# A change to a kernel

A Trainium2 kernel in raw Bass. Each change is traced through the code before it is run; then its result is given, and at the end why.

## The inputs

From the reference program:

~~~python
kernel_name = 'mk_xattn_ffn_d2_seqx_r2_418c9f'
~~~

The reference program's inputs, by name, type and shape:

~~~text
x: float32 [8, 100, 512]
ctx_1024: float32 [8, 722, 512]
L0_xattn_q_w: float32 [512, 512]
L0_xattn_q_b: float32 [512]
L0_xattn_k_w: float32 [512, 512]
L0_xattn_k_b: float32 [512]
L0_xattn_v_w: float32 [512, 512]
L0_xattn_v_b: float32 [512]
L0_xattn_o_w: float32 [512, 512]
L0_xattn_o_b: float32 [512]
L0_ffn_gamma: float32 [512]
L0_ffn_beta: float32 [512]
L0_ffn_Wg: float32 [8, 512]
L0_ffn_bg: float32 [8]
L0_ffn_W1: float32 [8, 2048, 512]
L0_ffn_b1: float32 [8, 2048]
L0_ffn_W2: float32 [8, 512, 2048]
L0_ffn_b2: float32 [8, 512]
L1_xattn_ln_g: float32 [512]
L1_xattn_ln_b: float32 [512]
L1_xattn_Wq: float32 [512, 1024]
L1_xattn_Wkv: float32 [512, 2048]
L1_xattn_Wm: float32 [512, 1024]
L1_xattn_Wo: float32 [1024, 512]
L1_xattn_bo: float32 [512]
L1_ffn_w_router: float32 [8, 512]
L1_ffn_w_gate: float32 [8, 1024, 512]
L1_ffn_w_up: float32 [8, 1024, 512]
L1_ffn_w_down: float32 [8, 512, 1024]
L1_ffn_ln_gamma: float32 [512]
L1_ffn_ln_beta: float32 [512]
~~~

## The kernel

This version passes the check below. Parts that the changes do not touch are left out, as marked.

~~~python
from contextlib import ExitStack
import numpy as np
import concourse.bass as bass
from concourse import mybir
F32 = mybir.dt.float32
F32R = mybir.dt.float32r
I32 = mybir.dt.int32
U32 = mybir.dt.uint32
ALU = mybir.AluOpType
ACT = mybir.ActivationFunctionType
AX = mybir.AxisListType.X
B, T, D, S = 8, 100, 512, 722
DC = D // 128
W = D + 2
E = 8
# ... lines 16 to 28 left out
class Steps:
    def __init__(self, eng, sem, first=0):
        self.eng, self.sem, self.first, self.n = eng, sem, first, 0
    def note(self, ins):
        self.n += 1
        return ins.then_inc(self.sem, 1)
    def settle(self):
        self.eng.wait_ge(self.sem, self.first + self.n)
    def link(self, ins):
        self.note(ins)
# ... lines 39 to 42 left out
        self.ps = ctx.enter_context(nc.psum_tensor("banks", [128, 8, 512], F32))
# ... lines 44 to 78 left out
def bc(ap, n):
    return ap.unsqueeze(len(ap.shape)).broadcast_to(list(ap.shape) + [n])
def aggregate(k, own, st, mv, rs, var_ready, some=range(B)):
    nc = k.nc
    for b in some:
        own.note(nc.vector.bn_aggr(mv[:, b, :], st[:, b, :]))
    own.settle()
    part = slice(some[0], some[-1] + 1)
    nc.vector.tensor_scalar(rs[:, part], mv[:, part, 1], EPS, None, ALU.add).then_inc(var_ready, 1)
# ... lines 88 to 90 left out
def both_norms(k, mv, rs):
    return k.nc.vector.tensor_scalar(rs, mv[:, :, 1], 1.0 + EPS, EPS * EPS, ALU.mult, ALU.add)
def at(tile, b):
    return tile[:, bass.ds(b, 1), :].rearrange("p b d -> p (b d)")
class RouteTiles:
# ... lines 96 to 121 left out
    def best_two(self, nc, own, b, logits, chosen):
        for j in range(2):
            best, oh, x = self.k.best[:, j, b:b + 1], self.k.oh[:, j, b, :], logits if j == 0 else self.lgt[:]
            own.link(nc.vector.tensor_reduce(best, x, AX, ALU.max))
            own.link(nc.vector.scalar_tensor_tensor(out=self.t1[:], in0=x, scalar=best, in1=self.rev[:],
                                                    op0=ALU.is_equal, op1=ALU.mult))
            own.link(nc.vector.tensor_reduce(self.sm[:], self.t1[:], AX, ALU.max))
            own.link(nc.vector.tensor_scalar(oh, self.rev[:], self.sm[:], None, ALU.is_equal))
            if j == 0:
                own.link(nc.vector.scalar_tensor_tensor(out=self.lgt[:], in0=oh, scalar=-3.0e38, in1=x,
                                                        op0=ALU.mult, op1=ALU.add))
        nc.vector.tensor_tensor(self.sel[:], self.k.oh[:, 0, b, :], self.k.oh[:, 1, b, :], ALU.add).then_inc(chosen, 1)
        nc.vector.tensor_scalar(self.neg[:], self.k.best[:, 0, b:b + 1], -1.0, None, ALU.mult).then_inc(chosen, 1)
# ... lines 135 to 139 left out
    def weights(self, nc, dve, own, b, raised, all_experts, first, second, weighed):
        dve.wait_ge(raised, b + 1)
        own.link(nc.vector.tensor_scalar(self.den[:], self.second[:], 1.0, None, ALU.add))
        if all_experts:
            own.link(nc.vector.scalar_tensor_tensor(out=self.den[:], in0=self.all[:], scalar=1e-8, in1=self.den[:],
                                                    op0=ALU.mult, op1=ALU.add))
        own.link(nc.vector.reciprocal(first, self.den[:]))
        nc.vector.tensor_tensor(second, first, self.second[:], ALU.mult).then_inc(weighed, 1)
    def slots(self, nc, dve, own, b, rank, count, read, slotted):
        own.note(nc.vector.tensor_tensor(self.rank[:], self.taken[:, b, :], rank, ALU.add))
        nc.vector.tensor_tensor(self.taken[:, b + 1, :], self.taken[:, b, :], count, ALU.add).then_inc(read, 1)
        own.settle()
        own.link(nc.vector.tensor_tensor(self.t2[:], self.k.oh[:, :, b, :],
                                         self.rank[:].unsqueeze(1).broadcast_to([T, 2, E]), ALU.mult))
        own.link(nc.vector.tensor_reduce(self.k.slotf[:, :, b], self.t2[:], AX, ALU.add))
        nc.vector.tensor_copy(self.k.slot[:, :, b], self.k.slotf[:, :, b]).then_inc(slotted, 1)
        dve.wait_ge(read, b + 1)
    def passes(self, nc, own):
# ... lines 158 to 160 left out
        own.link(v.tensor_scalar(npass[:], gap[:], float(CAP), 1.0, ALU.is_gt, ALU.add))
        for n in range(2, SPAN // CAP):
            own.link(v.scalar_tensor_tensor(out=npass[:], in0=gap[:], scalar=float(n * CAP), in1=npass[:],
                                            op0=ALU.is_gt, op1=ALU.add))
        own.note(v.memset(start[:, 0:1], 0.0))
        own.note(v.memset(tf[:, 0, :], 0.0))
        own.link(v.tensor_scalar(gap[:], npass[:], -float(CAP), float(SPAN), ALU.mult, ALU.add))
        for e in range(E):
            own.link(v.tensor_tensor(start[:, e + 1:e + 2], start[:, e:e + 1], npass[:, e:e + 1], ALU.add))
        own.link(v.tensor_tensor(self.passno[:], self.passno[:], start[0:1, 1:E + 1].unsqueeze(1)
                                 .broadcast_to([1, PASSES + 1, E]), ALU.is_ge))
        own.note(v.tensor_tensor(self.gaps[:], self.passno[:], gap[0:1, :].unsqueeze(1)
                                 .broadcast_to([1, PASSES + 1, E]), ALU.mult))
        own.note(v.tensor_reduce(tf[:, 0, 0:PASSES + 1], self.passno[:], AX, ALU.add))
        own.settle()
        own.note(v.tensor_reduce(self.gapsum[:], self.gaps[:], AX, ALU.add))
        own.link(v.tensor_scalar(tf[:, 0, :], tf[:, 0, :], float(E - 1), None, ALU.min))
        own.note(v.tensor_tensor(tf[:, 1, 0:PASSES + 1], tf[:, 1, 0:PASSES + 1], self.gapsum[:], ALU.add))
        own.link(v.tensor_copy(tf[:, 0, 15:16], start[0:1, E:E + 1]))
        own.note(v.tensor_copy(k.first_row[:, 0:PASSES + 1], tf[:, 1, 0:PASSES + 1]))
        own.link(v.tensor_copy(k.table[:], tf[:, 0, :]))
def front(k, ahead0):
    nc, a, ps = k.nc, k.a, k.ps
# ... lines 184 to 186 left out
    with ExitStack() as c:
        w = dict(zip("vokq", ahead0.raw))
        qb, kb, vb = (k.sb(c, f"a0_{n}b", [128, DC]) for n in "qkv")
# ... lines 190 to 194 left out
        ones = k.sb(c, "a0_ones", [128, T])
        vb_wide = k.sb(c, "a0_vb_wide", [128, DC, T])
# ... lines 197 to 215 left out
        wg = k.sb(c, "r0_wg", [128, DC, E])
        wgg, wgb = k.sb(c, "r0_wg_gamma", [128, DC, E]), k.sb(c, "r0_wg_beta", [128, DC, E])
        gam, bet = k.sb(c, "r0_gam", [128, DC]), k.sb(c, "r0_bet", [128, DC])
        bg = k.sb(c, "r0_bg", [T, E])
        lbias = k.sb(c, "r0_lbias", [T, E])
# ... lines 221 to 229 left out
        qkb_in, c_in = k.sem("a0_qkb_in"), k.sem("a0_c_in")
# ... lines 231 to 234 left out
        xnr, xt, xts = k.sem("a0_xn_ready"), k.sem("a0_x_turned"), k.sem("a0_xT_ready")
        pj, pjs = k.sem("a0_projected"), k.sem("a0_qk_ready")
        chd, cld = k.sem("a0_ctxhi_ready"), k.sem("a0_ctxlo_ready")
        whd, wld, vbw = k.sem("a0_w_hi"), k.sem("a0_w_lo"), k.sem("a0_vb_wide_ready")
# ... lines 239 to 244 left out
        g_in, wgs, lbm, lbs = k.sem("r0_w_in"), k.sem("r0_wg_scaled"), k.sem("r0_bias_product"), k.sem("r0_bias_ready")
# ... lines 246 to 261 left out
        with nc.Block() as block:
            @block.sync
            def _(sp):
# ... lines 265 to 284 left out
                sp.dma_start(vb[:], a["v_b"]).then_inc(c_in, 16)
                sp.dma_start(ob[:], a["o_b"].partition_broadcast(T)).then_inc(c_in, 16)
                sp.dma_start(wg[:], a["Wg0"].rearrange("(c p) e -> p c e", p=128)).then_inc(g_in, 16)
                sp.dma_start(gam[:], a["gam0"]).then_inc(g_in, 16)
                sp.dma_start(bet[:], a["bet0"]).then_inc(g_in, 16)
                sp.dma_start(bg[:], a["bg0"].partition_broadcast(T)).then_inc(g_in, 16)
# ... lines 291 to 331 left out
            def _(pool):
# ... lines 333 to 335 left out
                pool.memset(ones[:], 1.0).then_inc(made, 1)
# ... lines 337 to 341 left out
                                   base=0, pattern=[[-1, T]], channel_multiplier=1).then_inc(made_more, 1)
                pool.affine_select(out=r.upper[:], in_=ones[0:T, :], compare_op=ALU.is_gt, fill=0.0,
                                   base=0, pattern=[[1, T]], channel_multiplier=-1).then_inc(made_more, 1)
                def root_in(b):
                    pool.wait_ge(vin, b + 1)
                    pool.tensor_tensor(rs[:, b:b + 1], rs[:, b:b + 1], k.nhalf[:, 0:1], ALU.pow).then_inc(rin, 1)
                def add_bias(b):
                    pool.wait_ge(xnr, b + 1)
                    pool.tensor_tensor(k.x[:, b, :], k.x[:, b, :], ob[:], ALU.add).then_inc(obx, 1)
                def route_root(b):
                    pool.wait_ge(rva, b + 1)
                    pool.tensor_tensor(rrs[:, b, :], rrs[:, b, :], k.nhalf[:, 0:2], ALU.pow).then_inc(rstd, 1)
                def scatter(b):
                    pool.wait_ge(slotted, b + 1)
                    pool.wait_ge(weighed, b + 1)
                    pool.wait_ge(labelled, 2)
                    pool.wait_ge(copied, b + 1)
                    for j in range(2):
                        pool.indirect_dma_start(out=k.rows[0][:, :],
                                                out_offset=bass.IndirectOffsetOnAxis(ap=k.slot[:, j, b:b + 1], axis=0),
                                                in_=rows[:, b, :] if j == 0 else rows2[:, b % COPIES, :], in_offset=None)\
                            .then_inc(scattered[b], 16)
                for b in range(5):
                    root_in(b)
                pool.memset(zero[:], 0.0).then_inc(zmade, 1)
                pool.wait_ge(obs, 1)
                for b in range(B):
                    if b >= 1:
                        route_root(b - 1)
                    if b + 5 < B:
                        root_in(b + 5)
                    if b == 0:
                        add_bias(0)
                    if b + 1 < B:
                        add_bias(b + 1)
                    if b == 5:
                        pool.wait_ge(zeroed, 16 * len(ZERO_ROWS) + 16)
                    if b >= 5:
                        scatter(2 * (b - 5))
                        scatter(2 * (b - 5) + 1)
                route_root(B - 1)
                scatter(B - 2)
                scatter(B - 1)
                for b in range(B):
                    pool.wait_ge(scattered[b], 32)
            @block.tensor
            def _(pe):
                def split_product(bank, x, cols, w):
                    terms = [(p, q, cc) for cc in range(DC) for p, q in ((0, 0), (0, 1), (1, 0))]
                    for n, (p, q, cc) in enumerate(terms):
                        mm = nc.tensor.matmul(ps[0:T, bank, :], x[p][:, cc, cols], w[q][:, cc, :],
                                              start=n == 0, stop=n == len(terms) - 1)
                    return mm
                def turn_x(b, bank):
                    pe.wait_ge(xnr, b + 1)
                    for cc in range(DC):
                        mm = nc.tensor.transpose(ps[:, bank, T * cc:T * cc + T],
                                                 xn[b % 2][:, 128 * cc:128 * cc + 128], k.ident[0:T, 0:T])
                    mm.then_inc(xt, 1)
                def project_half(g, which, half):
                    src = xT if which == "q" else ctxT
                    if which == "q":
                        pe.wait_ge(xts, 2 * g + 2)
                    else:
                        pe.wait_ge(ctx_in[g], 32)
                    if g == 0:
                        pe.wait_ge(w_in[which], 16)
                    for mo in (2 * half, 2 * half + 1):
                        for cc in range(DC):
                            o = 2 * T * (mo % 2)
                            mm = nc.tensor.matmul(ps[:, 6 + half, o:o + 2 * T],
                                                  w[which][:, cc, 128 * mo:128 * mo + 128], src[g % 2][:, cc, :],
                                                  start=cc == 0, stop=cc == DC - 1)
                    mm.then_inc(pj, 1)
                def scores(b):
                    g, i = b // 2, b % 2
                    pe.wait_ge(pjs, 4 * g + 4)
                    if b >= 1:
                        pe.wait_ge(ts, 4 * b)
                    if b >= 2:
                        pe.wait_ge(rx, b - 1)
                    if b == 0:
                        pe.wait_ge(rounded, 2)
                        pe.wait_ge(lbs, 1)
                    cut = slice(T * i, T * i + T)
                    for q in range(4):
                        nc.tensor.matmul(ps[0:T, q, 0:4 * T], ident_r[:], mask_r[:].rearrange("p f t -> p (f t)"),
                                         start=True, stop=False)
                    for f in range(4):
                        for q in range(4):
                            rows_ = slice(HD0 * q, HD0 * q + HD0)
                            mm = nc.tensor.matmul(ps[0:T, q, T * f:T * f + T], qT[g % 2][rows_, f, cut],
                                                  kT[g % 2][rows_, f, cut], start=False, stop=f == 3)
                    mm.then_inc(s, 1)
                def values(b):
                    g, i = b // 2, b % 2
                    if b == 0:
                        pe.wait_ge(wld, 1)
                    else:
                        pe.wait_ge(yn, b)
                    pe.wait_ge(cld, g + 1)
                    split_product(4, (ch[g % 2], cl[g % 2]), slice(T * i, T * i + T), wv).then_inc(vd, 1)
                def output(b):
                    if b == 0:
                        pe.wait_ge(wld, 2)
                        pe.wait_ge(obs, 1)
                    pe.wait_ge(yl, b + 1)
                    split_product(5, (y_hi, y_lo), slice(0, T), wo).then_inc(od, 1)
                def turn_probabilities(b):
                    for q in range(4):
                        pe.wait_ge(e, 4 * b + q + 1)
                        for f in range(4):
                            mm = nc.tensor.transpose(ps[0:T, q, T * f:T * f + T],
                                                     P[:, 4 * q + f, :], k.ident[0:T, 0:T])
                        mm.then_inc(t, 1)
                def attended(b):
                    pe.wait_ge(ts, 4 * b + 4)
                    pe.wait_ge(vs, b + 1)
                    if b >= 1:
                        pe.wait_ge(os_, b)
                    else:
                        pe.wait_ge(obs, 1)
                    for f in range(4):
                        for q in range(4):
                            h = 4 * f + q
                            nc.tensor.matmul(ps[HD0 * q:HD0 * q + HD0, 4, T * f:T * f + T],
                                             v[b % 2][:, HD0 * h:HD0 * h + HD0], PT[:, 4 * q + f, :],
                                             start=True, stop=True)
                    for f in range(4):
                        for q in range(4):
                            mm = nc.tensor.matmul(ps[HD0 * q:HD0 * q + HD0, 5, T * f:T * f + T],
                                                  ones[0:T, 0:HD0], PT[:, 4 * q + f, :], start=True, stop=True)
                    mm.then_inc(ya, 1)
                def route_turn(b):
                    pe.wait_ge(rn, b + 1)
                    if turn_bank(b) == 0:
                        pe.wait_ge(ts, 4 * (b + 1) + 1)
                    else:
                        pe.wait_ge(rx, b)
                    for cc in range(DC):
                        mm = nc.tensor.transpose(ps[:, turn_bank(b), T * cc:T * cc + T], rows[:, b, 128 * cc:128 * cc + 128],
                                                 k.ident[0:T, 0:T])
                    mm.then_inc(rt, 1)
                def route_logits(b):
                    pe.wait_ge(rx, b + 1)
                    if b >= 1:
                        pe.wait_ge(rkc, b)
                    for cc in range(DC):
                        mm = nc.tensor.matmul(ps[0:T, 6, 0:E], rxT[:, cc, :], wgg[:, cc, :],
                                              start=cc == 0, stop=cc == DC - 1)
                    mm.then_inc(lg, 1)
                def route_rank(b):
                    pe.wait_ge(sel_r, 2 * b + 1)
                    nc.tensor.matmul(ps[0:T, 6, 0:E], r.upper[:], r.sel[:], start=True, stop=True)
                    nc.tensor.matmul(ps[0:T, 6, E:2 * E], ones[0:T, :], r.sel[:], start=True, stop=True).then_inc(rk, 1)
                def idle_products(n, wide):
                    for _ in range(n):
                        nc.tensor.matmul(ps[:, 7, :], wide[:, 0, 0:128], wide[:, 1, :], start=True, stop=True)
                pe.wait_ge(made_more, 3)
                turn_x(0, 4)
# ... lines 502 to 511 stand in the diff
                project_half(0, "k", 0)
                pe.wait_ge(pjs, 2)
                project_half(0, "k", 1)
                for b in range(B):
                    scores(b)
                    if block_at(b):
                        pe.wait_ge(pjs, first_half(*block_at(b)) - 1)
                        after(pe, rkc, b - 2)
                        project_half(*block_at(b), 0)
                    else:
                        after(pe, rx, b - 1)
# ... lines 523 to 531 stand in the diff
                        mm.then_inc(obm, 1)
                    if b >= 2:
                        if block_at(b):
                            pe.wait_ge(pjs, first_half(*block_at(b)) + 1)
                        route_logits(b - 2)
                    if b >= 1:
                        output(b - 1)
                    if b >= 2:
                        route_rank(b - 2)
                    if b + 3 < B:
                        pe.wait_ge(pjs, first_half(*block_at(b)))
                        turn_x(b + 3, 7)
                    turn_probabilities(b)
                    if block_at(b):
                        if b + 3 < B:
                            pe.wait_ge(xts, b + 4)
                        else:
                            pe.wait_ge(pjs, first_half(*block_at(b)))
                        project_half(*block_at(b), 1)
                    if b >= 1 and block_at(b):
                        route_turn(b - 1)
                    attended(b)
                    if not block_at(b):
                        route_turn(b - 1)
                route_logits(B - 2)
                idle_products(10, wo[0])
                output(B - 1)
                route_rank(B - 2)
                pe.wait_ge(e_hi, 1)
                idle_products(8, ahead0.hi[0])
                route_turn(B - 1)
                route_logits(B - 1)
                pe.wait_ge(rx, B)
                idle_products(5, ahead0.hi[0])
                route_rank(B - 1)
            @block.vector
            def _(dve):
                stats_own, own = Steps(dve, own_s), Steps(dve, own_r)
                def input_stats(b):
                    dve.wait_ge(x_in[b], 16)
                    stats_own.link(nc.vector.bn_stats(st[:, b, :], k.x[:, b, :]))
                    stats_own.link(nc.vector.bn_aggr(mv[:, b, :], st[:, b, :]))
                    nc.vector.tensor_scalar(rs[:, b:b + 1], mv[:, b, 1:2], EPS, None, ALU.add).then_inc(vin, 1)
                def normalise_rows(b):
                    dve.wait_ge(rin, b + 1)
                    if b >= 2:
                        dve.wait_ge(xt, b - 1)
                    nc.vector.tensor_scalar(xn[b % 2][:], k.x[:, b, :], mv[:, b, 0:1], rs[:, b:b + 1],
                                            ALU.subtract, ALU.mult).then_inc(xnr, 1)
                def projected(g, which, half):
                    if g == 0 and which == "q":
                        dve.wait_ge(qkb_in, 32)
                    dst, bias = (qT, qb) if which == "q" else (kT, kb)
                    if g >= 2:
                        dve.wait_ge(s, 2 * g - 2)
                    dve.wait_ge(pj, first_half(g, which) + half + 1)
                    m = slice(2 * half, 2 * half + 2)
                    nc.vector.tensor_tensor(dst[g % 2][:, m, :],
                                            ps[:, 6 + half, 0:4 * T].rearrange("p (m t) -> p m t", m=2),
                                            bc(bias[:, m], 2 * T), ALU.add).then_inc(pjs, 1)
                def context_low(g):
                    dve.wait_ge(chd, g + 1)
                    nc.vector.tensor_tensor(cl[g % 2][:], ctxT[g % 2][:], ch[g % 2][:].bitcast(F32), ALU.subtract)\
                        .then_inc(cld, 1)
                def weights_low(n, part, name):
                    dve.wait_ge(whd, n)
                    nc.vector.tensor_tensor(part[1][:], w[name][:], part[0][:].bitcast(F32), ALU.subtract)\
                        .then_inc(wld, 1)
                def highest(b):
                    dve.wait_ge(s, b + 1)
                    nc.vector.tensor_reduce(nmax[b % 2][:].rearrange("p (q f) -> p q f", f=4),
                                            ps[0:T, 0:4, 0:4 * T].rearrange("p q (f t) -> p q f t", f=4),
                                            AX, ALU.max, negate=True).then_inc(nm1, 1)
                    dve.wait_ge(nm1, b + 1)
                    if b >= 2:
                        dve.wait_ge(e, 4 * (b - 1))
                    nc.vector.tensor_scalar(nms[b % 2][:], nmax[b % 2][:], HD0 ** -0.5, None, ALU.mult).then_inc(nm, 1)
                def scaled(b):
                    dve.wait_ge(ya, b + 1)
                    nc.vector.reciprocal(rec[:].rearrange("p c t -> p (c t)"), ps[:, 5, 0:DC * T]).then_inc(yr, 1)
                    dve.wait_ge(yr, b + 1)
                    nc.vector.tensor_tensor(y[:].rearrange("p c t -> p (c t)"), ps[:, 4, 0:DC * T],
                                            rec[:].rearrange("p c t -> p (c t)"), ALU.mult).then_inc(yn, 1)
                    dve.wait_ge(yh, b + 1)
                    nc.vector.tensor_tensor(y_lo[:], y[:], y_hi[:].bitcast(F32), ALU.subtract).then_inc(yl, 1)
                def add_output(b):
                    xb = k.x[:, b, :]
                    dve.wait_ge(od, b + 1)
                    dve.wait_ge(obx, b + 1)
                    nc.vector.tensor_tensor(xb, xb, ps[0:T, 5, :], ALU.add).then_inc(os_, 1)
                    dve.wait_ge(os_, b + 1)
                    own.link(nc.vector.bn_stats(k.st[:, b, :], xb))
                    own.link(nc.vector.bn_aggr(rmv[:, b, :], k.st[:, b, :]))
                    own.note(nc.vector.tensor_scalar(rrs[:, b, 0:1], rmv[:, b, 1:2], 1.0 + EPS, EPS * EPS,
                                                     ALU.mult, ALU.add))
                    own.note(nc.vector.tensor_scalar(rrs[:, b, 1:2], rmv[:, b, 1:2], EPS, None, ALU.add))
                    own.settle()
                    dve.sem_inc(rva, 1)
                def route_rows(b):
                    dve.wait_ge(rstd, b + 1)
                    xb = k.x[:, b, :]
                    nc.vector.tensor_scalar(rows[:, b, 0:D], xb, rmv[:, b, 0:1], rrs[:, b, 0:1],
                                            ALU.subtract, ALU.mult).then_inc(rn, 1)
                    own.note(nc.vector.tensor_tensor(rnm[:, b:b + 1], rmv[:, b, 0:1], rrs[:, b, 1:2], ALU.mult))
                    own.link(nc.vector.tensor_scalar(rrs[:, b, 1:2], rrs[:, b, 1:2], 1.0, None, ALU.add))
                    dve.wait_ge(rn, b + 1)
                    nc.vector.tensor_scalar(xb, xb, rrs[:, b, 1:2], rnm[:, b:b + 1], ALU.mult, ALU.subtract)\
                        .then_inc(x_done, 1)
                    dve.wait_ge(x_done, b + 1)
                def route_best(b):
                    dve.wait_ge(lg, b + 1)
                    nc.vector.tensor_tensor(k.logits[:, b, :], ps[0:T, 6, 0:E], lbias[:], ALU.add).then_inc(lgc, 1)
                    dve.wait_ge(lgc, b + 1)
                    r.best_two(nc, own, b, k.logits[:, b, :], sel_r)
                def route_slot(b):
                    dve.wait_ge(rk, b + 1)
                    r.slots(nc, dve, own, b, ps[0:T, 6, 0:E], ps[0:T, 6, E:2 * E], rkc, slotted)
                def route_weights(b):
                    if b >= COPIES:
                        dve.wait_ge(scattered[b - COPIES], 32)
                        own.note(nc.vector.tensor_copy(rows2[:, b % COPIES, D:D + 1], r.ids[:, b:b + 1]))
                    r.weights(nc, dve, own, b, raised, True, rows[:, b, D + 1:W], rows2[:, b % COPIES, D + 1:W], weighed)
                def expert_weights_low(i):
                    dve.wait_ge(e_hi, i + 1)
                    nc.vector.tensor_tensor(ahead0.lo[i], ahead0.raw[i][:], ahead0.hi[i].bitcast(F32), ALU.subtract)
                input_stats(0)
                input_stats(1)
# ... lines 659 to 672 stand in the diff
                weights_low(1, wv, "v")
                input_stats(3)
                input_stats(4)
# ... lines 676 to 681 stand in the diff
                    highest(b)
                    if block_at(b):
                        projected(*block_at(b), 0)
                    if b % 2 == 0 and b // 2 + 1 < PAIRS:
                        context_low(b // 2 + 1)
                    if b + 3 < B and b >= 1:
                        normalise_rows(b + 3)
                    if b + 5 < B:
                        input_stats(b + 5)
# ... lines 691 to 698 stand in the diff
                    if b >= 1:
# ... lines 700 to 707 stand in the diff
                        projected(*block_at(b), 1)
                    if b >= 2:
                        route_weights(b - 2)
                scaled(B - 1)
                expert_weights_low(0)
                route_best(B - 2)
                add_output(B - 1)
                route_slot(B - 2)
                route_rows(B - 1)
                route_weights(B - 2)
                route_best(B - 1)
                route_weights(B - 1)
                route_slot(B - 1)
                r.passes(nc, own)
                expert_weights_low(1)
            @block.scalar
            def _(act):
                def turned_x(b, bank):
                    act.wait_ge(xt, b + 1)
                    i = b % 2
                    if b // 2 >= 2:
                        act.wait_ge(pj, first_half(b // 2 - 2, "q") + 2)
                    nc.scalar.copy(xT[b // 2 % 2][:, :, T * i:T * i + T],
                                   ps[:, bank, 0:DC * T].rearrange("p (c t) -> p c t", c=DC)).then_inc(xts, 1)
                def context_high(g):
                    act.wait_ge(ctx_in[g], 32)
                    if g >= 2:
                        act.wait_ge(vd, 2 * g - 2)
                    nc.scalar.copy(ch[g % 2][:], ctxT[g % 2][:]).then_inc(chd, 1)
                def weights_high(part, name):
                    act.wait_ge(w_in[name], 16)
                    nc.scalar.copy(part[0][:], w[name][:]).then_inc(whd, 1)
                def exponents(b):
                    act.wait_ge(nm, b + 1)
                    for q in range(4):
                        for f in range(4):
                            h = 4 * q + f
                            ins = nc.scalar.activation(P[:, h, :], ps[0:T, q, T * f:T * f + T], ACT.Exp,
                                                       bias=nms[b % 2][:, h:h + 1], scale=HD0 ** -0.5)
                        ins.then_inc(e, 1)
                def values(b):
                    act.wait_ge(vd, b + 1)
                    nc.scalar.copy(v[b % 2][:], ps[0:T, 4, :]).then_inc(vs, 1)
                def turned(b):
                    for q in range(4):
                        act.wait_ge(t, 4 * b + q + 1)
                        nc.scalar.copy(PT[:, 4 * q:4 * q + 4, :].rearrange("p h t -> p (h t)"),
                                       ps[0:T, q, 0:4 * T]).then_inc(ts, 1)
                def attended_high(b):
                    act.wait_ge(yn, b + 1)
                    nc.scalar.copy(y_hi[:], y[:]).then_inc(yh, 1)
                def route_turned(b):
                    act.wait_ge(rt, b + 1)
                    nc.scalar.copy(rxT[:].rearrange("p c t -> p (c t)"), ps[:, turn_bank(b), 0:DC * T]).then_inc(rx, 1)
                def rows_copied(b):
                    act.wait_ge(rn, b + 1)
                    if b >= COPIES:
                        act.wait_ge(scattered[b - COPIES], 32)
                    nc.scalar.copy(rows2[:, b % COPIES, 0:D], rows[:, b, 0:D]).then_inc(copied, 1)
                def route_raised(b):
                    r.exponentials(nc, act, b, sel_r, raised, True)
                def expert_weights_high(i):
                    act.wait_ge(raw_in[i], 16)
                    if i == 0:
                        act.wait_ge(vd, B)
                    else:
                        act.wait_ge(od, B)
                    nc.scalar.copy(ahead0.hi[i], ahead0.raw[i][:]).then_inc(e_hi, 1)
                act.wait_ge(made_more, 3)
                nc.scalar.copy(ident_r[:], k.ident[0:T, 0:T]).then_inc(rounded, 1)
                nc.scalar.copy(mask_r[:], mask[:].unsqueeze(1).broadcast_to([T, 4, T])).then_inc(rounded, 1)
                turned_x(0, 4)
                turned_x(1, 5)
                context_high(0)
                turned_x(2, 5)
                weights_high(wv, "v")
                for b in range(B):
                    if b >= 1:
                        attended_high(b - 1)
                    if b % 2 == 0 and b // 2 + 1 < PAIRS:
# ... lines 788 to 807 left out
def experts(k, layer, first, then):
    nc, a, ps = k.nc, k.a, k.ps
    L = f"e{layer}_"
# ... lines 811 to 820 left out
    with ExitStack() as c:
# ... lines 822 to 842 left out
        gam = k.sb(c, L + "gam", [128, DC])
        bet = k.sb(c, L + "bet", [128, DC])
        w_in = [k.sem(f"{L}w_in{q}") for q in range(Q)]
        c_in, ahead, stored = k.sem(L + "c_in"), k.sem(L + "ahead"), k.sem(L + "all_stored")
# ... lines 847 to 866 left out
        with nc.Block() as block:
            @block.sync
            def _(sp):
# ... lines 870 to 889 left out
                if not gated:
                    sp.dma_start(gam[:], a["gam0"]).then_inc(c_in, 16)
                    sp.dma_start(bet[:], a["bet0"]).then_inc(c_in, 16)
                    sp.dma_start(b1[:], a["b1"]).then_inc(b1_in, 16)
                else:
                    sp.dma_start(lb[:], a["bet1"].partition_broadcast(T)).then_inc(lb_in, 16)
                    sp.dma_start(then.lg[:], a["gam1"].partition_broadcast(T)).then_inc(then.g_in, 16)
# ... lines 897 to 905 left out
                if not gated:
                    for n in range(then.AHEAD):
                        sp.dma_start(then.ahead(n), then.chunk(a, n)).then_inc(ahead, 16)
                    sp.dma_start(then.gam[:], a["ln_g"]).then_inc(ahead, 16)
                    sp.dma_start(then.bet[:], a["ln_b"]).then_inc(ahead, 16)
# ... lines 911 to 914 left out
            def _(pool):
                pool.iota(dump[:], pattern=[[128, 2]], base=0, channel_multiplier=1,
                          allow_small_or_imprecise_dtypes=True).then_inc(made, 1)
                if gated:
                    pool.wait_ge(lb_in, 16)
                    for b in range(B):
                        pool.tensor_tensor(k.x[:, b, :], k.x[:, b, :], lb[:], ALU.add).then_inc(made, 1)
# ... lines 922 to 924 left out
                with pool.Fori(0, n) as j:
                    for s in range(2):
# ... lines 927 to 935 left out
                        pool.indirect_dma_start(out=k.sums[layer][:, :],
                                                out_offset=bass.IndirectOffsetOnAxis(ap=dest[:, s:s + 1], axis=0),
                                                in_=y[:, s, :], in_offset=None, compute_op=ALU.add).then_inc(y_out, 16)
# ... lines 939 to 1011 left out
            def _(dve):
# ... lines 1013 to 1020 left out
                else:
                    dve.sem_inc(y_b, 1)
                    dve.wait_ge(c_in, 32)
# ... lines 1024 to 1032 left out
                def rows(j):
# ... lines 1034 to 1037 left out
                    else:
                        for cc in range(DC):
                            ins = nc.vector.tensor_scalar(xf[:, cc, 0:128], ps[:, 6, 128 * cc:128 * cc + 128],
                                                          gam[:, cc:cc + 1], bet[:, cc:cc + 1], ALU.mult, ALU.add)
# ... lines 1042 to 1051 left out
                with dve.Fori(0, n) as j:
                    for kb in range(NB):
                        dve.wait_ge(out_done, NB * j + USED + kb - 3)
                        if gated:
                            dve.wait_ge(a_done, NB * j + kb + 1 + 2)
                            nc.vector.tensor_tensor(hf[kb % 4][:], gt[kb % 2][:], ps[:, 2 + kb % 2, 0:CAP],
                                                    ALU.mult).then_inc(f_done, 1)
# ... lines 1059 to 1076 left out
                    if gated:
                        nc.vector.tensor_scalar(y[:, 0, :], ps[:, 4, :], label[:, 0, 1:2], None, ALU.mult).then_inc(y_v, 1)
                        dve.wait_ge(y_v, j + 2)
                    else:
                        dve.wait_ge(y_p, j * 2 + 3)
                        for s in range(2):
                            if s == 1:
                                dve.wait_ge(out_done, NB * j + USED + NB)
                            nc.vector.scalar_tensor_tensor(out=y[:, s, :], in0=ps[:, 4 + s, :], scalar=label[:, s, 1:2],
                                                           in1=y[:, s, :], op0=ALU.mult, op1=ALU.add).then_inc(y_b, 1)
# ... lines 1087 to 1091 left out
            def _(act):
# ... lines 1093 to 1101 left out
                else:
                    act.sem_inc(f_done, 4)
                    act.wait_ge(c_in, 32)
# ... lines 1105 to 1109 left out
                def rows(j):
# ... lines 1111 to 1114 left out
                    else:
                        for cc in range(DC):
                            ins = nc.scalar.activation(xf[:, cc, 128:256], ps[:, 7, 128 * cc:128 * cc + 128],
                                                       ACT.Identity, bias=bet[:, cc:cc + 1], scale=gam[:, cc:cc + 1])
# ... lines 1119 to 1172 left out
class LastRows:
    def __init__(self, k, ctx, s1):
# ... lines 1175 to 1177 left out
        self.g_in = k.ahead_sem("f_gamma_in")
def finish(k, last):
    nc, a = k.nc, k.a
    BY_DVE = 3
    with ExitStack() as c:
# ... lines 1183 to 1189 left out
        z_in, g_in = k.take(last.sums_in), k.take([last.g_in])[0]
# ... lines 1191 to 1193 left out
        with nc.Block() as block:
# ... lines 1195 to 1202 left out
            def _(pool):
# ... lines 1204 to 1208 left out
                for b in range(BY_DVE, B):
                    pool.wait_ge(sqd, b - BY_DVE + 1)
                    pool.tensor_scalar(rs[:, b:b + 1], sq[:, b:b + 1], 1.0 / D, EPS, ALU.mult, ALU.add).then_inc(eps, 1)
# ... lines 1212 to 1214 left out
            def _(dve):
                own = Steps(dve, own_v)
                def statistics(b):
# ... lines 1218 to 1220 left out
                    nc.vector.tensor_scalar(rs[:, b:b + 1], mv[:, b, 1:2], EPS, None, ALU.add).then_inc(va, 1)
                def centre(b):
                    if b < BY_DVE:
                        shift, op = mv[:, b, 0:1], ALU.subtract
                    else:
                        dve.wait_ge(ng, b - BY_DVE + 1)
                        shift, op = nm[:, b:b + 1], ALU.add
                    if b >= 3:
                        dve.wait_ge(fin, b - 2)
                    nc.vector.scalar_tensor_tensor(out=u[b % 3][:], in0=z[:, b, :], scalar=shift, in1=lg[:],
                                                   op0=op, op1=ALU.mult).then_inc(un, 1)
                def added(b):
                    dve.wait_ge(un, b + 1)
                    dve.wait_ge(ri, b + 1)
                    nc.vector.scalar_tensor_tensor(out=k.x[:, b, :], in0=u[b % 3][:], scalar=rs[:, b:b + 1],
                                                   in1=k.x[:, b, :], op0=ALU.mult, op1=ALU.add).then_inc(fin, 1)
                for b in range(BY_DVE):
                    statistics(b)
                dve.wait_ge(g_in, 16)
# ... lines 1240 to 1253 left out
class Attention1:
    AHEAD = 2
    def __init__(self, k, ctx):
# ... lines 1257 to 1261 left out
        self.gam = k.sb(ctx, "a1_gam", [128, DC])
        self.bet = k.sb(ctx, "a1_bet", [128, DC])
# ... lines 1264 to 1275 left out
def project(k, s1):
    nc, a, ps = k.nc, k.a, k.ps
    N = 4 * T
    with ExitStack() as c:
# ... lines 1280 to 1310 left out
        with nc.Block() as block:
# ... lines 1312 to 1436 left out
            def _(dve):
# ... lines 1438 to 1444 left out
                def statistics(n):
                    dve.wait_ge(x_in[n // 2], 16)
                    for b in (n, n + 1):
                        own.note(nc.vector.bn_stats(k.st[:, b, :], k.x[:, b, :]))
                    own.settle()
                    for b in (n, n + 1):
                        own.note(nc.vector.bn_aggr(mv[:, b, :], k.st[:, b, :]))
# ... lines 1452 to 1455 left out
                def rows_scaled(b):
                    dve.wait_ge(t_done, b + 1)
                    for cc in range(DC // 2, DC):
                        ins = nc.vector.tensor_scalar(xf[:, cc, T * b:T * b + T], ps[:, row_bank(b, cc), T * cc:T * cc + T],
                                                      s1.gam[:, cc:cc + 1], s1.bet[:, cc:cc + 1], ALU.mult, ALU.add)
                    ins.then_inc(xf_v, 1)
                def rows_normal(b):
# ... lines 1463 to 1465 left out
                    nc.vector.tensor_scalar(xn[b % 2][:], k.x[:, b, :], mv[:, b, 0:1], rs[:, b:b + 1],
                                            ALU.subtract, ALU.mult).then_inc(xn_r, 1)
# ... lines 1468 to 1488 left out
                for t in range(2):
                    for i in range(2):
                        for half in range(2):
                            dve.wait_ge(st_free, 4 * t + 2 * i + half + 1)
                            for m in (1, 3):
                                job = 8 * i + 4 * half + m
                                dve.wait_ge(pj, 16 * t + job + 8 + 1)
                                nc.vector.tensor_scalar(stage[half][:, :, m, :],
                                                        ps[:, m, 0:N].rearrange("p (b t) -> p b t", t=T),
                                                        scale[t], None, ALU.mult).then_inc(st_v, 1)
# ... lines 1499 to 1510 left out
            def _(act):
                act.sem_inc(st_a, 2)
                nc.scalar.copy(hi[0][:], raw[0]).then_inc(hi_done, 1)
                for b in range(B):
                    act.wait_ge(t_done, b + 1)
                    for cc in range(DC // 2):
                        ins = nc.scalar.activation(xf[:, cc, T * b:T * b + T], ps[:, row_bank(b, cc), T * cc:T * cc + T],
                                                   ACT.Identity, bias=s1.bet[:, cc:cc + 1], scale=s1.gam[:, cc:cc + 1])
# ... lines 1519 to 1549 left out
class FirstWeights:
    LOADED = 3
    def __init__(self, k, ctx, layer, parts=None, xs=None):
        L = f"e{layer}_"
# ... lines 1554 to 1560 left out
def attend(k, s1, ahead1):
    nc, a, ps = k.nc, k.a, k.ps
# ... lines 1563 to 1571 left out
    with ExitStack() as c:
# ... lines 1573 to 1587 left out
        wg = k.sb(c, "r1_wg", [128, DC, E])
# ... lines 1589 to 1593 left out
        ones = k.sb(c, "r1_ones", [T, T])
# ... lines 1595 to 1630 left out
        with nc.Block() as block:
            @block.sync
            def _(sp):
# ... lines 1634 to 1659 left out
                sp.dma_start(wg[:], a["Wg1"].rearrange("(c p) e -> p c e", p=128)).then_inc(w_in, 16)
# ... lines 1661 to 1676 left out
            def _(pool):
                pool.memset(ones[:], 1.0).then_inc(made, 1)
                r.constants(pool, made)
                pool.wait_ge(made, 1 + r.CONSTANTS)
                pool.affine_select(out=r.upper[:], in_=ones[:], compare_op=ALU.is_gt, fill=0.0,
# ... lines 1682 to 1691 left out
                def bias(b):
# ... lines 1693 to 1695 left out
                    pool.tensor_tensor(xb, xb, bo[:], ALU.add).then_inc(biased, 1)
# ... lines 1697 to 1727 left out
            def _(pe):
# ... lines 1729 to 1822 left out
                def route_logits(b):
# ... lines 1824 to 1827 left out
                    for cc in range(DC):
                        mm = nc.tensor.matmul(ps[0:T, 7, 0:E], rxT[:, cc, :], wg[:, cc, :],
                                              start=cc == 0, stop=cc == DC - 1)
                    mm.then_inc(lg, 1)
                def route_rank(b):
# ... lines 1833 to 1837 left out
                    nc.tensor.matmul(ps[0:T, 7, E:2 * E], ones[:], r.sel[:], start=True, stop=True).then_inc(rk, 1)
# ... lines 1839 to 1893 left out
            def _(dve):
# ... lines 1895 to 1915 left out
                def normalise(p, m, two):
# ... lines 1917 to 1921 left out
                    nc.vector.tensor_scalar(to[:], to[:], rinv[:, h:h + 1], None, ALU.mult)\
# ... lines 1923 to 1929 left out
                def add_output(b):
# ... lines 1931 to 1933 left out
                    nc.vector.tensor_tensor(xb, xb, ps[0:T, 7, :], ALU.add).then_inc(os_, 1)
# ... lines 1935 to 1937 left out
                def route_stats(b):
                    dve.wait_ge(stats_ready, b + 1)
                    own.link(nc.vector.bn_aggr(mv[:, b, :], k.st[:, b, :]))
                    nc.vector.tensor_scalar(rs[:, b:b + 1], mv[:, b, 1:2], EPS, None, ALU.add).then_inc(va, 1)
                def route_rows(b):
                    dve.wait_ge(rstd, b + 1)
                    after(dve, scattered[b % 2], 16 * (b // 2))
                    nc.vector.tensor_scalar(rows[b % 2][:, 0:D], k.x[:, b, :], mv[:, b, 0:1], rs[:, b:b + 1],
                                            ALU.subtract, ALU.mult).then_inc(rn, 1)
# ... lines 1947 to 1954 left out
                def route_weights(b):
                    after(dve, scattered2, 16 * b)
                    dve.wait_ge(cl_done, DC * min(b + 3, B))
                    own.note(nc.vector.tensor_copy(rows[b % 2][:, D:D + 1], r.ids[:, b:b + 1]))
                    own.note(nc.vector.tensor_copy(rows2[:, D:D + 1], r.ids[:, b:b + 1]))
# ... lines 1960 to 2113 left out
def lay_out(i):
# ... lines 2115 to 2122 left out
    return {k_: np.ascontiguousarray(v) for k_, v in {
# ... lines 2124 to 2127 left out
        "Wg0": g[q0 + "Wg"].T, "bg0": g[q0 + "bg"],
# ... lines 2129 to 2145 left out
~~~

## The check

Each version is built for the chip and then run in the instruction-level simulator with its race detector on. The run must end, and the outputs must be finite and agree with the reference within bounds. A version can fail by a data race, a semaphore race, a deadlock, NaN or inf, wrong values, a read of memory that it has not written, or a refusal by the build. The simulator fills memory that was never written with NaN and refuses most reads of bytes that still belong to an earlier tile.

## Change 1, to the kernel above

~~~diff
--- before.py
+++ after.py
@@ -502,10 +502,6 @@
                 turn_x(1, 5)
                 project_half(0, "q", 0)
                 project_half(0, "q", 1)
-                pe.wait_ge(wgs, 1)
-                for cc in range(DC):
-                    mm = nc.tensor.matmul(ps[0:T, 3, 0:E], ones[:], wgb[:, cc, :], start=cc == 0, stop=cc == DC - 1)
-                mm.then_inc(lbm, 1)
                 pe.wait_ge(xts, 2)
                 turn_x(2, 5)
                 pe.wait_ge(pjs, 1)
@@ -523,9 +519,14 @@
                         idle_products(6, wo[0])
                     values(b)
                     if b == 0:
+                        pe.wait_ge(xts, 3)
+                        pe.wait_ge(wgs, 1)
+                        for cc in range(DC):
+                            mm = nc.tensor.matmul(ps[0:T, 5, 0:E], ones[:], wgb[:, cc, :], start=cc == 0, stop=cc == DC - 1)
+                        mm.then_inc(lbm, 1)
                         pe.wait_ge(vbw, 1)
                         pe.wait_ge(w_in["o"], 16)
-                        pe.wait_ge(xts, 3)
+                        pe.wait_ge(lbs, 1)
                         for cc in range(DC):
                             mm = nc.tensor.matmul(ps[0:T, 5, :], vb_wide[:, cc, :], w["o"][:, cc, :],
                                                   start=cc == 0, stop=cc == DC - 1)
@@ -659,14 +660,9 @@
                 normalise_rows(0)
                 normalise_rows(1)
                 input_stats(2)
-                dve.wait_ge(g_in, 64)
-                own.note(nc.vector.tensor_tensor(wgg[:], wg[:], bc(gam[:], E), ALU.mult))
-                nc.vector.tensor_tensor(wgb[:], wg[:], bc(bet[:], E), ALU.mult).then_inc(wgs, 1)
                 normalise_rows(2)
                 projected(0, "q", 0)
                 projected(0, "q", 1)
-                dve.wait_ge(lbm, 1)
-                nc.vector.tensor_tensor(lbias[:], ps[0:T, 3, 0:E], bg[:], ALU.add).then_inc(lbs, 1)
                 context_low(0)
                 projected(0, "k", 0)
                 projected(0, "k", 1)
@@ -676,6 +672,11 @@
                 dve.wait_ge(made, 4 + r.CONSTANTS)
                 nc.vector.tensor_copy(rows[:, :, D], r.ids[:]).then_inc(labelled, 1)
                 nc.vector.tensor_copy(rows2[:, :, D], r.ids[:, 0:COPIES]).then_inc(labelled, 1)
+                dve.wait_ge(c_in, 32)
+                nc.vector.tensor_copy(vb_wide[:], bc(vb[:], T)).then_inc(vbw, 1)
+                dve.wait_ge(g_in, 64)
+                own.note(nc.vector.tensor_tensor(wgg[:], wg[:], bc(gam[:], E), ALU.mult))
+                nc.vector.tensor_tensor(wgb[:], wg[:], bc(bet[:], E), ALU.mult).then_inc(wgs, 1)
                 for b in range(B):
                     if b >= 1:
                         scaled(b - 1)
@@ -691,8 +692,9 @@
                     if b >= 2:
                         route_best(b - 2)
                     if b == 0:
-                        dve.wait_ge(c_in, 32)
-                        nc.vector.tensor_copy(vb_wide[:], bc(vb[:], T)).then_inc(vbw, 1)
+                        dve.wait_ge(lbm, 1)
+                        nc.vector.tensor_tensor(lbias[:], ps[0:T, 5, 0:E], bg[:], ALU.add).then_inc(lbs, 1)
+                        normalise_rows(3)
                         weights_low(2, wo, "o")
                         dve.wait_ge(obm, 1)
                         nc.vector.tensor_tensor(ob[:], ob[:], ps[0:T, 5, :], ALU.add).then_inc(obs, 1)
@@ -700,8 +702,6 @@
                         add_output(b - 1)
                     if b >= 2:
                         route_slot(b - 2)
-                    if b == 0:
-                        normalise_rows(3)
                     if b >= 1:
                         route_rows(b - 1)
                     if block_at(b):
~~~

### Trace

1. The hunks in order.
 - PE prologue: removes `pe.wait_ge(wgs, 1)`, four matmuls into `ps[0:T, 3, 0:E]` from `ones` and `wgb`, and the `lbm` increment.
 - PE loop, `b == 0`, after `values(b)`: adds `xts` 3, `wgs` 1, the same product into bank 5 with the `lbm` increment, then `vbw`, `w_in["o"]`, and a new `pe.wait_ge(lbs, 1)` before the `vb_wide` product into bank 5.
 - DVE prologue: removes the `wgg`/`wgb` products and the bank 3 read into `lbias` with its `lbs` increment.
 - DVE before the loop: adds the `c_in` wait, the `vb_wide` copy (`vbw`), the `g_in` wait and the `wgg`/`wgb` products (`wgs`).
 - DVE loop, `b == 0`, after the `route_best` place: removes the `vb_wide` copy, adds the `lbm` wait, `lbias` from bank 5 (`lbs`) and `normalise_rows(3)`.
 - DVE loop: removes the later `normalise_rows(3)`.

2. PE prologue after the edit. The order is `turn_x(0, 4)`, `turn_x(1, 5)`, both q halves, `pe.wait_ge(xts, 2)`, `turn_x(2, 5)`, `pe.wait_ge(pjs, 1)`, `project_half(0, "k", 0)`, `pe.wait_ge(pjs, 2)`, `project_half(0, "k", 1)`. Does anything here lean on the removed `wgs` wait? `turn_x(2, 5)` waits `xnr` 3 and overwrites bank 5 after `xts` 2, the ACT read of bank 5 for row 1. The k halves reuse banks 6 and 7 after `pjs` 1 and 2. None reads `wgb` or `wgg`, so nothing in the prologue depended on it.

3. DVE prologue after the edit. `normalise_rows(2)` waits `rin` 3 and `xt` 1, both supplied without `wgs`. `projected(0, "q", 0)` and half 1 wait `pj` 1 and 2, issued by PE before any removed line. The k halves follow likewise. The new `dve.wait_ge(c_in, 32)` and `dve.wait_ge(g_in, 64)` count DMAs: two of 16 on `c_in`, four of 16 on `g_in`. In the `sp` listing the two `c_in` loads come directly before the `g_in` loads, and the passing code already waited for all of `g_in` before `normalise_rows(2)`, so the loads do not hang on anything later. This stretch runs through to `wgs` 1.

4. New readers' data. `wgb` (DVE write, `wgs`) is read by PE after `pe.wait_ge(wgs, 1)`. `vb_wide` is ordered by `pe.wait_ge(vbw, 1)`. `ones` comes from Pool through `made`, and PE opened with `pe.wait_ge(made_more, 3)`. Operands are SBUF in and PSUM out for PE, and DVE takes one PSUM input (`ps[0:T, 5, 0:E]`) with `bg` from SBUF, which the Trainium skill's page on PSUM allows. The legality question closes.

5. Bank 5 order in the new block. The ACT copy of row 2 out of bank 5 is the third `xts` increment, and PE waits `xts` 3 before the bias product. DVE reads columns 0 to 7 after `lbm` 1 and raises `lbs`; PE waits `lbs` 1 before it overwrites the bank with 512 columns. DVE then waits `obm` 1 before reading. Taken by itself the hand-off is ordered in both directions, and no two engines share the bank at one time.

6. Who else waits on `lbs`? The body of `scores(b)`, which no hunk touches, holds `if b == 0:` `pe.wait_ge(rounded, 2)` and `pe.wait_ge(lbs, 1)`. In the old code the product and the DVE add both stood ahead of the loop, so that wait guarded bank 3 against the mask matmuls `ps[0:T, q, 0:4 * T]`. Question: does anything still raise `lbs` before `scores(0)`?

7. Run PE in the new order. Loop entry at b = 0: `scores(0)` first waits `pjs` 4, which DVE supplies with two q and two k additions. Then `rounded` 2, from ACT's two copies. Then `lbs` 1, with the semaphore at 0. The product that raises `lbm` stands after `values(b)`, later in the same iteration on the same queue. PE does not get past its wait to issue it, so `lbm` stays 0.

8. Run DVE in the new order. The sole printed `lbs` increment is the `lbias` add, now inside the loop at b = 0 behind `dve.wait_ge(lbm, 1)`. Before it DVE must also pass `highest(0)`, whose first line is `dve.wait_ge(s, b + 1)`, that is `s` 1. The increment of `s` is on the last score matmul of `scores(0)`. So DVE stops at `highest(0)` with `s` at 0, and even past that point it could not get past `lbm` 1.

9. Could a different queue break the circle? ACT's printed prologue ends with `turned_x(2, 5)` and `weights_high`; it touches `xts` and `whd`, and `exponents(0)` needs `nm` from DVE. Pool handles `rin`, `zmade`, and waits `obs` 1, which DVE gives only later. Neither raises `lbs`, `lbm` or `s` in the printed lines. ACT's loop tail is left out, but the semaphore named `r0_bias_ready` belongs to the DVE add. Two cycles hold: PE `scores(0)` needs `lbs`, which needs `lbm`, which PE issues after `scores(0)`; and PE needs `lbs` while DVE needs `s`.

10. Remaining places. `normalise_rows(3)` moved earlier needs `rin` 4 and `xt` 2, both met before the loop, and its `xn[1]` was last read by `turn_x(1, 5)`. The third iteration and the last are never reached. `route_logits(0)`, the first reader of `wgg`, comes at b = 2 and matters only past the stall.

11. Weighing. The data hand-offs of the moved block are ordered, and no unordered access was found before the stall. The untouched `pe.wait_ge(lbs, 1)` in `scores(0)` is reached at b = 0 on every schedule, and its only increment depends on a product behind it in program order. The forecast is a deadlock of PE and DVE, with ACT and Pool stuck behind them.

Verdict before the run: it deadlocks (chance of passing: 2 in 100).

### Result

The version deadlocked.

~~~text
DeadlockException: Deadlock detected!
simulate(): machine quiescent with 60 timeline(s) still parked — deadlock:
  core 0 I-101: parked on SemWait { wait: SyncWait { sync_type: semaphore, id: 136, ant_name: Some("a0_qk_ready"), wait_mode: sem_ge_imm, wait_value: Some(6), wait_reg: None }, receive_overhead_ns: 0 }
  core 0 I-1644: parked on SemWait { wait: SyncWait { sync_type: semaphore, id: 145, ant_name: Some("a0_scores"), wait_mode: sem_ge_imm, wait_value: Some(1), wait_reg: None }, receive_overhead_ns: 7 }
  core 0 I-225: parked on SemWait { wait: SyncWait { sync_type: semaphore, id: 143, ant_name: Some("a0_ob_ready"), wait_mode: sem_ge_imm, wait_value: Some(1), wait_reg: None }, receive_overhead_ns: 8 }
  core 0 I-2364: parked on SemWait { wait: SyncWait { sync_type: semaphore, id: 147, ant_name: Some("a0_scaled_max"), wait_mode: sem_ge_imm, wait_value: Some(1), wait_reg: None }, receive_overhead_ns: 8 }
[cut]
~~~

## Trying a fix

Steps 7 and 8 found it: I-1644, parked on `a0_scores` at 1, fits `highest(0)`, starved by `scores(0)` waiting for `lbs`. The bias product left bank 3, so that wait guards nothing there; the added `pe.wait_ge(lbs, 1)` guards bank 5.

~~~diff
--- before.py
+++ after.py
@@ -423,5 +423,4 @@
                     if b == 0:
                         pe.wait_ge(rounded, 2)
-                        pe.wait_ge(lbs, 1)
                     cut = slice(T * i, T * i + T)
                     for q in range(4):
~~~

`scores(0)` can now raise `s`; DVE passes `highest(0)` while PE reaches the product that raises `lbm`, and `lbs` returns before bank 5 is overwritten. The later reader of `lbias` in `route_best(0)` stays ordered through `lbs` 1, PE and `obm` 1. No count changes. The remaining risk is a wait in the left-out ACT or SP lines, or a hidden second fault; both look small. Chance of passing: 89 in 100.

The patched version passed the check.

The run confirms that the wait in `scores(0)` was the only obstacle and that the bank 5 hand-off is clean in the check; the patched version was not run on a chip. The patch cures the fault and keeps the whole change: every line that the change moved stays where it was put. It adds no order.

## Why change 1 failed

A queue cannot pass a wait whose increment depends on an instruction later on that same queue. The rule follows from the code's program order. Before the change, the product and the `lbias` addition stood ahead of both loops, so `pe.wait_ge(lbs, 1)` in `scores(0)` could be met and kept the mask matmuls off bank 3 until DVE had read it. A chip's engines would be expected to hang on the same semaphores; not run.

The trace in hindsight. The forecast of a deadlock was right. Steps 6 to 8 decided it and hold. The passing run of the patched version also settles what rested on left-out lines: the loads of step 3 arrive, ACT's loop tail of step 9 does not block, and the bank 5 hand-off of step 5 runs clean in the simulator.

To carry over. When a product and its evacuation move later on their queues, find every wait on their semaphores, also in helpers the diff leaves alone. Check that no wait needs an increment that depends, directly or through other queues, on an instruction behind that wait on its own queue.
